# A change to a kernel

A Trainium2 kernel in raw Bass. Each change is traced through the code before it is run; then its result is given, and at the end why.

## The inputs

From the reference program:

~~~python
kernel_name = 'mk_xattn_ffn_d4_seqx_r4_756ab0'
~~~

The reference program's inputs, by name, type and shape:

~~~text
x: float32 [16, 256, 256]
ctx_2048: float32 [16, 256, 512]
itok_Bx1_68_817: int32 [16, 1]
mask_BxS2_if0: int32 [16, 256]
mask_BxS2_ik0: int32 [16, 256]
mask_BxS2_fk1: float32 [16, 256]
L0_xattn_b: float32 [256]
L0_ffn_router_w: float32 [256, 8]
L0_ffn_w1: float32 [8, 256, 1024]
L0_ffn_w2: float32 [8, 1024, 256]
L0_ffn_bias: float32 [1, 1, 256]
L1_xattn_W_in: float32 [256, 256]
L1_xattn_b_in: float32 [256]
L1_xattn_g_res: float32 [256]
L1_xattn_g_init: float32 [512]
L1_ffn_gate_w: float32 [8, 256]
L1_ffn_w_gate: float32 [8, 256, 352]
L1_ffn_w_up: float32 [8, 256, 352]
L1_ffn_w_down: float32 [8, 352, 256]
L1_ffn_sw_gate: float32 [256, 352]
L1_ffn_sw_up: float32 [256, 352]
L1_ffn_sw_down: float32 [352, 256]
L1_ffn_shared_gate_w: float32 [1, 256]
L2_xattn_b: float32 [1]
L2_ffn_n1_w: float32 [256]
L2_ffn_n2_w: float32 [256]
L2_ffn_wq: float32 [256, 256]
L2_ffn_wk: float32 [256, 256]
L2_ffn_wv: float32 [256, 256]
L2_ffn_wo: float32 [256, 256]
L2_ffn_qn_w: float32 [16]
L2_ffn_kn_w: float32 [16]
L2_ffn_gate_w: float32 [4, 256]
L2_ffn_e0_up: float32 [512, 256]
L2_ffn_e0_down: float32 [256, 512]
L2_ffn_e1_w1: float32 [512, 256]
L2_ffn_e1_w2: float32 [512, 256]
L2_ffn_e1_down: float32 [256, 512]
L2_ffn_e2_l1: float32 [512, 256]
L2_ffn_e2_l2: float32 [512, 512]
L2_ffn_e2_l3: float32 [512, 512]
L2_ffn_e2_l4: float32 [256, 512]
L2_ffn_e3_down: float32 [256, 256]
L2_ffn_e3_up: float32 [512, 256]
L2_ffn_e3_out: float32 [256, 512]
L3_xattn_W_src: float32 [512, 512]
L3_xattn_b_src: float32 [512]
L3_xattn_W_tgt: float32 [256, 256]
L3_xattn_b_tgt: float32 [256]
L3_xattn_W_out: float32 [256, 512]
L3_xattn_b_out: float32 [256]
L3_ffn_weight: float32 [256, 256]
L3_ffn_bias: float32 [256]
~~~

## The kernel

This version passes the check below. Parts that the changes do not touch are left out, as marked.

~~~python
from contextlib import ExitStack
import numpy as np
import concourse.bass as bass
from concourse import mybir
P = 128
F32 = mybir.dt.float32
BF16 = mybir.dt.bfloat16
I32 = mybir.dt.int32
U32 = mybir.dt.uint32
ALU = mybir.AluOpType
ACT = mybir.ActivationFunctionType
AX = mybir.AxisListType
# ... lines 13 to 58 left out
class Norm:
# ... lines 60 to 188 left out
    def on_vector(self, dve, before=lambda dve, q: None, after=lambda dve: None):
# ... lines 190 to 229 left out
    def root(self, pool, which, q):
        if which == 0 or self.double:
            g = slice(q * self.GQ, (q + 1) * self.GQ)
            if self.given is None:
                pool.wait_ge(self.root_in[which], q + 1)
            elif which == 1:
                pool.wait_ge(self.root_in[which], 1)
            self.nc.gpsimd.tensor_tensor(out=(self.rstd, self.rstd2)[which][:, g],
                                         in0=(self.sq, self.sq2)[which][:, g], in1=self.g.mhalf[:, 0:self.GQ],
                                         op=ALU.pow).then_inc(self.roots[which], 1)
    def on_pool(self, pool, before=lambda pool, q: None):
        if self.given is not None:
            self.root(pool, 0, 3)
            self.root(pool, 1, 3)
# ... lines 244 to 252 left out
        self.root(pool, 0, 0)
        before(pool, 2)
        self.root(pool, 0, 1)
        self.root(pool, 1, 0)
        before(pool, 3)
        self.root(pool, 0, 2)
        self.root(pool, 1, 1)
        self.root(pool, 0, 3)
        self.root(pool, 1, 2)
        self.root(pool, 1, 3)
# ... lines 263 to 292 left out
    def hi_part(self, act, n):
        act.wait_ge(self.t_turned, n + 1)
        self.nc.scalar.activation(self.turned[0][:, :, n * S:(n + 1) * S],
                                  self.ps[n % 4][:, :, :, :].rearrange("p k u q -> p k (u q)"), ACT.Copy
                                  ).then_inc(self.t_hi, 1)
    def on_scalar(self, act):
        if self.by_act:
            for q in range(self.NQ):
# ... lines 301 to 303 left out
                for n in range(q * self.GQ // TB, (q + 1) * self.GQ // TB):
                    self.hi_part(act, n)
# ... lines 306 to 311 left out
        for n in range(NT // TB if self.turned else 0):
            if n and n % (self.GQ // TB) == 0:
                self.odd_tiles(act, n // (self.GQ // TB) + 1)
            self.hi_part(act, n)
# ... lines 316 to 334 left out
def attention_stage(nc, g, name, heads, kv, q_res, out_res, keys=None, causal=False, clears=(), moments=None):
    dh = D // heads
    rows = 1024 // heads
    per = P // rows
# ... lines 339 to 360 left out
    with Stage(nc, name) as st:
        kvb = st.sb("kv", [P, 2, TB, 2 * D])
        qs = [st.sb(f"qs{i}", [P, TB, heads, rows], F16) for i in range(2)]
        ks = [st.sb(f"ks{i}", [P, TB, heads, rows], F16) for i in range(2)]
# ... lines 365 to 410 left out
        with nc.Block() as block:
            @block.sync
            def _(sp):
# ... lines 414 to 432 left out
                for j, i, n in slots():
# ... lines 434 to 447 left out
                    if i == COPY_AT and 0 <= h < NH:
                        sp.wait_ge(nm_rows, h + 1)
                        for a in range(per):
                            row = a * rows + aux + 2
# ... lines 452 to 459 left out
            def _(pool):
# ... lines 461 to 527 left out
                for j, i, n in slots():
# ... lines 529 to 541 left out
                    if moments is not None and i == 0 and j >= 15 and j % 8 == 7 and j // 8 < Norm.NQ + 1:
                        moments.root(pool, j // 8 - 1)
                    if moments is not None and moments.double and i == 0 and j >= 17 and j % 8 == 1 and j // 8 < Norm.NQ + 1:
                        moments.root(pool, j // 8 - 2, 1)
            @block.tensor
            def _(pe):
                pe.wait_ge(consts, n_consts)
                def score(n, u):
                    h = n // HALF
                    j, r0 = n % HALF // per, n % per * rows
# ... lines 552 to 558 left out
                    m = pe.matmul(S_ps[n % SB][:, s_at[u]:s_at[u] + key_to[u]],
                                  qT[h // 2 % (RING // 2)][r0:r0 + rows, h % 2 * 4 + j, u * P:u * P + P],
                                  kT[h % RING][r0:r0 + rows, j, 0:key_to[u]], start=True, stop=True)
                    if u == TB - 1:
                        m.then_inc(scored, 1)
                def scoreT(n, u):
                    h = n // HALF
                    j, r0 = n % HALF // per, n % per * rows
# ... lines 567 to 571 left out
                    m = pe.matmul(ST_ps[n % 2][:, t_at[u]:t_at[u] + S - query_from[u]],
                                  kT[h % RING][r0:r0 + rows, j, u * P:u * P + P],
                                  qT[h // 2 % (RING // 2)][r0:r0 + rows, h % 2 * 4 + j, query_from[u]:S], start=True, stop=True)
# ... lines 575 to 623 left out
                for j, i, n in slots():
# ... lines 625 to 637 left out
                    if i in TURN_K_AT and 0 <= j + 2 < NH:
                        turn_keys(j + 2, TURN_K_AT.index(i))
# ... lines 640 to 751 left out
def load_stage(nc, g, io):
    with Stage(nc, "load") as st:
# ... lines 754 to 765 left out
        with nc.Block() as block:
# ... lines 767 to 784 left out
            def _(pool):
# ... lines 786 to 795 left out
                for q in range(3):
                    moments.root(pool, q)
# ... lines 798 to 869 left out
class Router:
    def __init__(self, g, w, experts, c, kind, shared=False, to=None):
        self.g, self.w, self.E, self.c, self.kind, self.shared, self.to = g, w, experts, c, kind, shared, to
        self.n_cols = experts + (1 if shared else 0)
        self.n = 0
    def place(self, st, banks=None):
# ... lines 876 to 889 left out
        if self.to is not None:
# ... lines 891 to 906 left out
    def fill(self, pool):
        nc, E = self.g.nc, self.E
        nc.gpsimd.iota(self.order_i[:, :], pattern=[[-1, E]], base=E, channel_multiplier=0).then_inc(self.consts, 1)
        if self.to is None:
# ... lines 911 to 937 left out
    def rank(self, pe):
        if self.to is None:
# ... lines 940 to 948 left out
    def banks_read(self, pe):
# ... lines 950 to 952 left out
        if self.to is not None:
# ... lines 954 to 960 left out
    def copy_ranks(self, act):
        if self.to is None:
# ... lines 963 to 982 left out
    def choose(self, dve):
# ... lines 984 to 986 left out
        sgate, c, to = self.sgate, self.c, self.to
# ... lines 988 to 1009 left out
        if self.to is not None:
            for i in range(2):
                nc.vector.tensor_copy(self.oh_b[i][:, :, :], oh[i][:, :, :]).then_inc(self.oh_done, 1)
        if self.shared:
# ... lines 1014 to 1016 left out
            yield from self.then(dve, nc.vector.tensor_scalar(c[:, :, 0 if to is not None else E], sgate[:, :], 1.0 / WS, None, ALU.mult))
    def assign(self, dve):
        nc, E, kind, to, c = self.g.nc, self.E, self.kind, self.to, self.c
        pr, tmp, cand, oh, pw, rs, order = self.pr, self.tmp, self.cand, self.oh, self.pw, self.rs, self.order
        if to is not None:
# ... lines 1022 to 1031 left out
        if to is not None:
# ... lines 1033 to 1040 left out
            else:
# ... lines 1042 to 1058 left out
                yield from self.then(dve, nc.vector.tensor_scalar(to.weight_row[:, :], expert[:, :], lane[:, 0:1], None,
                                             ALU.add))
            for i in range(2):
# ... lines 1062 to 1076 left out
                if kind == "capacity":
# ... lines 1078 to 1080 left out
                    yield from self.then(dve, nc.vector.tensor_copy(to.read_row[i][:, :], slot[:, :]))
# ... lines 1082 to 1084 left out
                    yield from self.then(dve, nc.vector.tensor_copy(to.write_row[i][:, :], slot[:, :]))
                else:
                    yield from self.then(dve, nc.vector.tensor_copy(to.read_row[i][:, :], slot[:, :]))
                    yield from self.then(dve, nc.vector.tensor_copy(to.write_row[i][:, :], slot[:, :]))
                nc.vector.tensor_scalar(to.weight[i][:, :], pw[i][:, :], 1.0 / WS, None, ALU.mult).then_inc(self.assigned, 1)
# ... lines 1090 to 1094 left out
def choose_stage(nc, name, router, hi, lo):
    with Stage(nc, name) as st:
        router.L = st.ps("L", [P, NT, router.n_cols])
        with nc.Block() as block:
# ... lines 1099 to 1108 left out
            def _(dve):
                router.split(dve)
                for _ in router.choose(dve):
                    pass
# ... lines 1113 to 1133 left out
class Piece:
    def __init__(self, mat, slot, n, src, dst, cols, rows):
        self.mat, self.slot, self.n = mat, slot, n
        self.src, self.dst, self.cols, self.rows = src, dst, cols, rows
def experts_stage(nc, g, name, hi, lo, c, experts, rows_out=None, packed=None, send=None, bias=None, moments=None, pack=None, pour=None, raw=None, router=None):
# ... lines 1139 to 1211 left out
    with Stage(nc, name) as st:
# ... lines 1213 to 1243 left out
        if send is not None:
            send.place(st)
        if moments is not None:
            moments.place(st)
        if pack is not None:
            pack.place(st)
# ... lines 1250 to 1277 left out
        with nc.Block() as block:
            @block.sync
            def _(sp):
# ... lines 1281 to 1329 left out
                if pack is not None:
                    pack.begin_move(sp)
                    pack.load(sp, 0)
                    pack.load(sp, 1)
                    for e in range(pack.experts):
                        pack.store(sp, e)
                        if e + 2 < pack.experts:
                            pack.load(sp, e + 2)
                    pack.end_move(sp)
# ... lines 1339 to 1343 left out
            def _(pool):
# ... lines 1345 to 1348 left out
                if pack is not None:
                    pack.fill(nc)
                if router is not None and send is not None:
                    pool.wait_ge(router.assigned, 2)
                if send is not None:
                    send.send(nc, pool)
# ... lines 1355 to 1357 left out
                for q in range(Norm.NQ - 1 if moments is not None else 0):
                    moments.root(pool, q)
# ... lines 1360 to 1462 left out
            def _(act):
                def convert(k):
# ... lines 1465 to 1468 left out
                    nc.scalar.activation(wh[p.n % 2][0:p.rows, p.dst:p.dst + p.cols],
                                         wf[p.slot][0:p.rows, p.src:p.src + p.cols], ACT.Copy, scale=WS
# ... lines 1471 to 1486 left out
                for un in plan:
# ... lines 1488 to 1490 left out
                    if un.l < len(experts[un.n].hidden):
                        for f, (f0, fn) in enumerate(lay.chunks):
# ... lines 1493 to 1498 left out
                            if send is not None:
                                send.hi_part(nc, act)
                    else:
                        for t in range(un.at - un.n * tiles, un.at - un.n * tiles + gt):
                            if t < len(later):
                                convert(later[t])
                            if send is not None:
                                send.hi_part(nc, act)
                        if pack is not None and un.a == 0:
                            pack.hi_part(act, un.i)
                    copy(next_block(un))
            @block.vector
            def _(dve):
                def convert(k):
                    p = pieces[k]
                    dve.wait_ge(w_hi, k + 1)
                    nc.vector.scalar_tensor_tensor(wl[p.n % 2][0:p.rows, p.dst:p.dst + p.cols],
                                                   wf[p.slot][0:p.rows, p.src:p.src + p.cols], WS,
                                                   wh[p.n % 2][0:p.rows, p.dst:p.dst + p.cols],
# ... lines 1518 to 1522 left out
                if router is not None:
                    for _ in router.choose(dve):
                        pass
                assigning = router.assign(dve) if router is not None else iter(())
                def assign(most):
                    for _ in range(most):
                        next(assigning, None)
                for un in plan:
                    ex, a = experts[un.n], un.a
                    lay, later = layer_of(un), of_expert[un.n + 1]
                    if router is not None and send is None and un is first_down:
                        assign(100)
                    if un.l < len(ex.hidden):
                        for f, (f0, fn) in enumerate(lay.chunks):
# ... lines 1537 to 1549 left out
                            if un is not plan[0]:
                                assign(STEPS)
                            if send is not None:
                                send.lo_part(nc, dve)
                        continue
                    for u in range(gt):
# ... lines 1556 to 1573 left out
                        assign(STEPS)
                        if send is not None:
                            send.lo_part(nc, dve)
                    if pack is not None and a == 0:
                        pack.lo_part(dve, un.i)
# ... lines 1579 to 1582 left out
class Moments:
# ... lines 1584 to 1625 left out
    def root(self, pool, q, which=0):
        g = self.quarter(q)
        pool.wait_ge(self.root_in[which], q + 1)
        self.nc.gpsimd.tensor_tensor(out=(self.rstd, self.rstd2)[which][:, g], in0=(self.sq, self.sq2)[which][:, g],
                                     in1=self.g.mhalf[:, 0:self.GQ], op=ALU.pow).then_inc(self.roots[which], 1)
def linear_stage(nc, g, name, parts, cols, post, held, gained=False, begin=None, prepare=None, finish=None, moments=None):
    wf, gain_sb, vec = held
    KT = sum(w for _, _, w in parts)
    with Stage(nc, name) as st:
# ... lines 1635 to 1640 left out
        with nc.Block() as block:
# ... lines 1642 to 1650 left out
            def _(pool):
                for t in range(NT if prepare is not None else 0):
                    prepare(pool, t).then_inc(prepared, 1)
                    if moments is not None and t % Norm.GQ == 7 and t // Norm.GQ:
                        moments.root(pool, t // Norm.GQ - 1)
                for q in range(Norm.NQ - 1 if moments is not None and prepare is None else 0):
                    moments.root(pool, q)
# ... lines 1658 to 1696 left out
def ready(st, mats, gain=None, vector=None, cols=None):
    rows = sum(m.shape[0] for m in mats)
    a, b = cols or (0, mats[0].shape[1])
    wf = st.sb("ready_w", [P, rows // P, b - a])
# ... lines 1701 to 1717 left out
class Depool:
# ... lines 1719 to 1782 left out
    def root(self, pool, q):
        pool.wait_ge(self.means, q + 1)
        v = slice(q * self.GROUP * TB, (q + 1) * self.GROUP * TB)
        self.g.nc.gpsimd.tensor_tensor(out=self.rstd[:, v], in0=self.ss[:, v], in1=self.g.mhalf[:, v], op=ALU.pow
                                       ).then_inc(self.roots, 1)
# ... lines 1788 to 1922 left out
def qkv_stage(nc, g, name, hi, lo, wf, q_gain, k_gain, q, k_rows, kv, xin):
    HEADS, dh, QT, QN, AHEAD = 16, D // 16, 4, NT // 4, 3
    scale = dh ** -0.5
    with Stage(nc, name) as st:
# ... lines 1927 to 1941 left out
        with nc.Block() as block:
            @block.sync
            def _(sp):
# ... lines 1945 to 1947 left out
                rows = kv.rearrange("b (u p) n -> (b u) p n", p=P)
# ... lines 1949 to 1953 left out
                for t in range(NT):
                    sp.wait_ge(v_left, t + 1)
                    sp.dma_start(rows[t, :, D:2 * D], vb[t % 4][:, :]).then_inc(v_kept[t % 4], 16)
# ... lines 1957 to 1982 left out
            def _(act):
                nc.scalar.activation(wh[:, :, :], wf[:, :, :], ACT.Copy, scale=WS).then_inc(w_hi, 1)
                def root(n):
                    act.wait_ge(mean_set, n + 1)
                    v = slice(n * QT, (n + 1) * QT)
                    nc.scalar.activation(rt[:, v, :], ms[:, v, :], ACT.Sqrt).then_inc(rooted, 1)
                for t in range(NT):
# ... lines 1990 to 2001 left out
                    if t % QT == 0 and n:
                        root(n - 1)
                root(QN - 1)
# ... lines 2005 to 2066 left out
def fp8_stage(nc, g, io, xn, out):
    GQ = 8
    with Stage(nc, "fp8") as st:
# ... lines 2070 to 2087 left out
        pick, rows = st.sb("pick", [P, P], BF16), st.sb("rows", [P, D], BF16)
# ... lines 2089 to 2091 left out
        with nc.Block() as block:
# ... lines 2093 to 2103 left out
            def _(pool):
                nc.gpsimd.tensor_copy(ident_b[:, :], g.ident[:, :]).then_inc(ident_set, 1)
                nc.gpsimd.memset(pick[:, :], 0.0).then_inc(row_set, 1)
                nc.gpsimd.memset(rows[:, :], 0.0).then_inc(row_set, 1)
# ... lines 2108 to 2115 left out
            def _(dve):
# ... lines 2117 to 2121 left out
                nc.vector.tensor_reduce(mx[:, 0:1], xn[:, :, :].rearrange("p t d -> p (t d)"), AX.X, ALU.max,
# ... lines 2123 to 2152 left out
                for r in range(3):
                    at = slice(32 * r, 32 * r + 1)
                    then(nc.vector.tensor_copy(part_b[:, :], bias[:, :]))
                    then(nc.vector.tensor_copy(rows[at, :], part_b[at, :]))
# ... lines 2157 to 2175 left out
            def _(pe):
                pe.wait_ge(ident_set, 1)
                pe.wait_ge(w_rounded, 1)
                for t in range(NT + 1):
# ... lines 2180 to 2187 left out
                    if t:
# ... lines 2189 to 2194 left out
                        pe.matmul(Y[b % 2][:, 0:D], pick[:, :], rows[:, :], start=True, stop=False)
# ... lines 2196 to 2200 left out
            def _(act):
                act.wait_ge(scl_set, 1)
                def scale(q):
                    if q >= 2:
                        act.wait_ge(rounded, q - 1)
                    nc.scalar.activation(y[q % 2][:, :, :], xn[:, q * GQ:(q + 1) * GQ, :], ACT.Copy,
# ... lines 2207 to 2223 left out
class Send:
    GQ, BEHIND, EVERY = 4, 11, 6
    def __init__(self, xn, to, rows, ring=NT // GQ, behind=BEHIND, every=EVERY):
        self.xn, self.to, self.rows = xn, to, rows
        self.at_hi = self.at_lo = 0
        self.ring, self.behind, self.every = ring, behind, every
    def place(self, st):
        self.parts = st.sb("parts", [P, self.ring * self.GQ, 2 * D], F16)
        self.s_hi, self.s_lo = st.sem("s_hi"), st.sem("s_lo")
        self.sent = [st.sem(f"sent{r}") for r in range(self.ring)]
    def place_of(self, t):
        return t % (self.ring * self.GQ)
    def part_at(self, slot):
        k = slot - self.behind
        if k < self.ring:
            return k
        k -= self.ring - 1
        return self.ring - 1 + k // self.every if k % self.every == 0 else -1
    def hi_parts(self, nc, act):
        for t in range(0, NT, self.GQ):
            nc.scalar.activation(self.parts[:, t:t + self.GQ, 0:D], self.xn[:, t:t + self.GQ, :], ACT.Copy
                                 ).then_inc(self.s_hi, 1)
    def hi_part(self, nc, act):
        k, G = self.part_at(self.at_hi), self.GQ
        self.at_hi += 1
        if 0 <= k < NT // G:
            if k >= self.ring:
                act.wait_ge(self.sent[k % self.ring], k // self.ring * 2 * G * 16)
            a = self.place_of(k * G)
            nc.scalar.activation(self.parts[:, a:a + G, 0:D], self.xn[:, k * G:(k + 1) * G, :], ACT.Copy
                                 ).then_inc(self.s_hi, 1)
    def lo_part(self, nc, dve):
        k, G = self.part_at(self.at_lo), self.GQ
        self.at_lo += 1
        if 0 <= k < NT // G:
            dve.wait_ge(self.s_hi, k + 1)
            a = self.place_of(k * G)
            nc.vector.tensor_tensor(self.parts[:, a:a + G, D:2 * D], self.xn[:, k * G:(k + 1) * G, :],
                                    self.parts[:, a:a + G, 0:D], ALU.subtract).then_inc(self.s_lo, 1)
    def lo_parts(self, nc, dve):
        for t in range(0, NT, self.GQ):
            dve.wait_ge(self.s_hi, t // self.GQ + 1)
            nc.vector.tensor_tensor(self.parts[:, t:t + self.GQ, D:2 * D], self.xn[:, t:t + self.GQ, :],
                                    self.parts[:, t:t + self.GQ, 0:D], ALU.subtract).then_inc(self.s_lo, 1)
    def send(self, nc, pool, between=lambda t: None):
        for t in range(NT):
            between(t)
            if t % self.GQ == 0:
                pool.wait_ge(self.s_lo, t // self.GQ + 1)
            for i in range(2):
                nc.gpsimd.indirect_dma_start(
                    self.rows[:, :], bass.IndirectOffsetOnAxis(ap=self.to.write_row[i][:, t:t + 1], axis=0),
                    self.parts[:, self.place_of(t), :], None, bounds_check=self.rows.shape[0] - 1, oob_is_err=False
                ).then_inc(self.sent[t // self.GQ % self.ring], 16)
        for r in range(self.ring):
            pool.wait_ge(self.sent[r], 2 * NT * 16 // self.ring)
def dispatch_stage(nc, name, send, pack, depool, router):
    G = depool.GROUP
    EVERY = B // G // pack.experts
    with Stage(nc, name) as st:
        send.place(st)
        pack.place(st)
        depool.place(st)
        router.R_ps, router.T_ps = [v[:, :, :].rearrange("p u n -> p (u n)") for v in depool.V]
        with nc.Block() as block:
            @block.sync
            def _(sp):
                depool.vectors(sp)
                for b in range(2 * G):
                    depool.fetch(sp, b)
                pack.begin_move(sp)
                pack.load(sp, 0)
                for b in range(2 * G, depool.RING):
                    depool.fetch(sp, b)
                pack.load(sp, 1)
                for q in range(B // G):
                    for b in range(q * G, (q + 1) * G):
                        depool.fetch(sp, b + depool.RING)
                    if q % EVERY == EVERY - 1:
                        e = q // EVERY
                        pack.store(sp, e)
                        if e + 2 < pack.experts:
                            pack.load(sp, e + 2)
                    for b in range(G):
                        depool.store(sp, (q - 1) * G - 1 + b)
                for b in range((B // G - 1) * G - 1, B):
                    depool.store(sp, b)
                pack.end_move(sp)
                depool.all_stored(sp)
# ... lines 2313 to 2326 stand in the diff
                        pack.hi_part(act, b // (G * EVERY))
                depool.keep(act, B - 1)
# ... lines 2329 to 2362 stand in the diff
                router.rank(pe)
                pe.wait_ge(router.rank_copies, 2)
                depool.on_tensor(pe)
class Project:
    RING = 4
    def __init__(self, ctx, w, bias, out, mask):
        self.ctx, self.w, self.bias, self.out, self.mask = ctx, w, bias, out, mask
    def place(self, st, g):
        KC, N = DC // P, 2 * D
        self.g = g
        self.wf = st.sb("c_wf", [P, KC, N])
        self.wh, self.wl = st.sb("c_wh", [P, KC, N], F16), st.sb("c_wl", [P, KC, N], F16)
        self.bf, self.bh = st.sb("c_bf", [P, N]), st.sb("c_bh", [P, N], F16)
        self.brow, self.ones = st.sb("c_brow", [P, N], F16), st.sb("c_ones", [P, P], F16)
        self.scale = st.sb("c_scale", [P, NT])
        self.cb = [st.sb(f"c_cb{i}", [P, TB, DC]) for i in range(3)]
        self.hi = [st.sb(f"c_hi{i}", [P, KC, P], F16) for i in range(self.RING)]
        self.lo = [st.sb(f"c_lo{i}", [P, KC, P], F16) for i in range(self.RING)]
        self.kv = [st.sb(f"c_kv{i}", [P, N]) for i in range(4)]
        self.T = [st.ps(f"c_T{i}", [P, KC, P]) for i in range(2)]
        self.Q = [st.ps(f"c_Q{i}", [P, N]) for i in range(2)]
        self.b_zero, self.b_in, self.w_in = st.sem("c_b_zero"), st.sem("c_b_in"), st.sem("c_w_in")
        self.w_hi, self.ready = st.sem("c_w_hi"), st.sem("c_ready")
        self.ctx_in = [st.sem(f"c_ctx_in{i}") for i in range(3)]
        self.turned, self.hi_done, self.lo_done = st.sem("c_turned"), st.sem("c_hi_done"), st.sem("c_lo_done")
        self.multiplied, self.left = st.sem("c_multiplied"), st.sem("c_left")
        self.stored = [st.sem(f"c_stored{i}") for i in range(4)]
    def on_sync(self, sp):
        sp.dma_start(self.wf[:, :, :], self.w.rearrange("(k p) f -> p k f", p=P)).then_inc(self.w_in, 16)
        sp.wait_ge(self.b_zero, 1)
        for r in range(2):
            sp.dma_start(self.bf[32 * r:32 * r + 1, :], self.bias.rearrange("(o a) -> o a", o=1)
                         ).then_inc(self.b_in, 16)
        dst = self.out.rearrange("b (u p) n -> (b u) p n", p=P)
        for t in range(NT + 6):
            if t % TB == 0 and t // TB < B:
                b = t // TB
                if b >= 3:
                    sp.wait_ge(self.turned, (b - 2) * TB)
                sp.dma_start(self.cb[b % 3][:, :, :], self.ctx[b, :, :].rearrange("(t p) d -> p t d", p=P)
                             ).then_inc(self.ctx_in[b % 3], 16)
            s = t - 6
            if s >= 0:
                sp.wait_ge(self.left, s + 1)
                sp.dma_start(dst[s, :, :], self.kv[s % 4][:, :]).then_inc(self.stored[s % 4], 16)
        for i in range(4):
            sp.wait_ge(self.stored[i], NT // 4 * 16)
    def on_tensor(self, pe):
        KC, N = DC // P, 2 * D
        def turn(t):
            if t % TB == 0:
                pe.wait_ge(self.ctx_in[t // TB % 3], (t // TB // 3 + 1) * 16)
            if t >= 2:
                pe.wait_ge(self.hi_done, t - 1)
                pe.wait_ge(self.lo_done, t - 1)
            for k in range(KC):
                m = pe.transpose(self.T[t % 2][:, k, :], self.cb[t // TB % 3][:, t % TB, k * P:k * P + P],
                                 self.g.ident[:, :])
            m.then_inc(self.turned, 1)
        def multiply(t):
            pe.wait_ge(self.lo_done, t + 1)
            if t >= 2:
                pe.wait_ge(self.left, t - 1)
            hi, lo, q = self.hi[t % self.RING], self.lo[t % self.RING], self.Q[t % 2]
            pe.matmul(q[:, :], self.ones[:, :], self.brow[:, :], start=True, stop=False)
            for x, v in ((hi, self.wh), (hi, self.wl), (lo, self.wh)):
                for k in range(KC):
                    m = pe.matmul(q[:, :], x[:, k, :], v[:, k, :], start=False, stop=(x is lo and k == KC - 1))
            m.then_inc(self.multiplied, 1)
        for t in range(NT + 2):
            if t < NT:
                turn(t)
            if t == 0:
                pe.wait_ge(self.ready, 4)
            if t >= 2:
                multiply(t - 2)
    def on_scalar(self, act):
        nc = self.g.nc
        act.wait_ge(self.w_in, 16)
        nc.scalar.activation(self.wh[:, :, :], self.wf[:, :, :], ACT.Copy, scale=WS).then_inc(self.w_hi, 1)
# ... lines 2443 to 2474 left out
    def lo_part(self, dve, t):
        dve.wait_ge(self.hi_done, t + 1)
        self.g.nc.vector.tensor_tensor(self.lo[t % self.RING][:, :, :], self.T[t % 2][:, :, :],
                                       self.hi[t % self.RING][:, :, :], ALU.subtract).then_inc(self.lo_done, 1)
def combine_stage(nc, g, name, to, rows, norm, project=None, fetch=()):
    NB = 8
    with Stage(nc, name) as st:
# ... lines 2482 to 2487 left out
        with nc.Block() as block:
# ... lines 2489 to 2499 left out
            def _(pool):
                def gather(pool, q):
                    for n in range(q * 2 * norm.GQ, (q + 1) * 2 * norm.GQ):
                        if n >= NB:
                            pool.wait_ge(added, n - NB + 1)
                        nc.gpsimd.indirect_dma_start(
                            yb[n % NB][:, :], None, rows[:, :],
                            bass.IndirectOffsetOnAxis(ap=to.read_row[n % 2][:, n // 2:n // 2 + 1], axis=0)
# ... lines 2508 to 2510 left out
            def _(dve):
                if project is not None:
                    project.begin_vector(dve)
                def add(dve, q):
                    if project is not None and q == 1:
                        project.lo_part(dve, 6)
                        project.lo_part(dve, 7)
                    elif project is not None and q > 1:
                        project.lo_part(dve, 8 * q - 2)
                        project.lo_part(dve, 8 * q - 1)
                    for n in range(q * 2 * norm.GQ, (q + 1) * 2 * norm.GQ):
# ... lines 2522 to 2524 left out
                        if project is not None and n % 16 >= 5 and n % 2:
                            project.lo_part(dve, 8 * q + (n % 16 - 5) // 2)
# ... lines 2527 to 2529 left out
                        nc.vector.scalar_tensor_tensor(g.x[:, t, :], yb[n % NB][:, :],
                                                       to.weight[n % 2][:, t:t + 1], g.x[:, t, :],
# ... lines 2532 to 2544 left out
                def after(dve):
                    if project is not None:
                        project.lo_part(dve, 30)
                        project.lo_part(dve, 31)
# ... lines 2549 to 2559 left out
class Pack:
# ... lines 2561 to 2563 left out
        self.places, self.cols = [], 0
        for a, b in mats:
            self.places.append(self.cols)
            self.cols += -(-a // P) * b
        self.n_dma = sum((a // P > 0) + (a % P > 0) for a, _ in mats)
    def place(self, st):
        self.wf = [st.sb(f"pk_wf{i}", [P, self.cols]) for i in range(2)]
        self.wp = [st.sb(f"pk_wp{i}", [P, 2 * self.cols], F16) for i in range(2)]
        self.w_in = [st.sem(f"pk_in{i}") for i in range(2)]
        self.stored = [st.sem(f"pk_stored{i}") for i in range(2)]
        self.w_hi, self.w_lo, self.zeroed = st.sem("pk_hi"), st.sem("pk_lo"), st.sem("pk_zeroed")
    def fill(self, nc):
        rest = self.mats[-1][1]
        for v in self.wf:
            nc.gpsimd.memset(v[:, self.cols - rest:self.cols], 0.0).then_inc(self.zeroed, 1)
    def begin_move(self, sp):
        sp.wait_ge(self.zeroed, 2)
    def load(self, sp, e):
        if e >= 2:
            sp.wait_ge(self.w_lo, e - 1)
        wf, w_in = self.wf[e % 2], self.w_in[e % 2]
        for (a, b), at, load in zip(self.mats, self.places, self.loads):
            src, full = load(self.first + e), a // P
            sp.dma_start(wf[:, at:at + full * b].rearrange("p (k f) -> p k f", f=b),
                         src[0:full * P, :].rearrange("(k p) f -> p k f", p=P)).then_inc(w_in, 16)
            if a % P:
                sp.dma_start(wf[0:a % P, at + full * b:at + (full + 1) * b], src[full * P:a, :]
                             ).then_inc(w_in, 16)
    def store(self, sp, e):
        sp.wait_ge(self.w_lo, e + 1)
        at = (self.first + e) * P
        sp.dma_start(self.packed[at:at + P, :], self.wp[e % 2][:, :]).then_inc(self.stored[e % 2], 16)
    def end_move(self, sp):
        for i in range(2):
            sp.wait_ge(self.stored[i], self.experts // 2 * 16)
    def hi_part(self, act, e):
        act.wait_ge(self.w_in[e % 2], (e // 2 + 1) * self.n_dma * 16)
        if e >= 2:
            act.wait_ge(self.stored[e % 2], e // 2 * 16)
        self.nc.scalar.activation(self.wp[e % 2][:, 0:self.cols], self.wf[e % 2][:, :], ACT.Copy, scale=WS
                                  ).then_inc(self.w_hi, 1)
    def lo_part(self, dve, e):
        dve.wait_ge(self.w_hi, e + 1)
        self.nc.vector.scalar_tensor_tensor(self.wp[e % 2][:, self.cols:2 * self.cols], self.wf[e % 2][:, :], WS,
                                            self.wp[e % 2][:, 0:self.cols], ALU.mult, ALU.subtract
                                            ).then_inc(self.w_lo, 1)
class Shared:
    pass
def split_input(nc, g, own, name, fetch):
    hi, lo = own.sb("hi", [P, KD, NT * P], F16), own.sb("lo", [P, KD, NT * P], F16)
    with Stage(nc, name) as st:
        xn = st.sb("xn", [P, NT, D])
        norm_stage(nc, name + "n", Norm(nc, g, g.x, xn, turned=(hi, lo), fetch=fetch, given=True))
    return hi, lo
def at_expert(weights):
    return lambda n: weights[bass.ds(n, 1), :, :].rearrange("o i f -> (o i) f")
GATED_MATS = [(D, F1), (D, F1), (F1, D)]
def gated_weights(io):
    return [lambda e, w=w: io["L1_ffn_" + w][e, :, :] for w in ("w_gate", "w_up", "w_down")]
def router_columns(st, router, shared=None):
    E = router.shape[1]
    w = st.sb("router", [P, KD, E + (shared is not None)])
    fetch = [(w[:, :, 0:E], router.rearrange("(k p) e -> p k e", p=P))]
    if shared is not None:
        fetch.append((w[:, :, E:E + 1], shared.rearrange("(k p) e -> p k e", p=P)))
    return w, fetch
def capacity_layer(nc, g, io, deps):
    n_rows, rows = g.rows0.shape[0], g.rows0
    results = nc.dram_tensor("results0", (n_rows, D), F32).ap()
    to = g.to[0]
    with Stage(nc, "l0q") as tmp:
        xn = tmp.sb("xn", [P, NT, D])
        router = Router(g, None, E0, None, "capacity", to=to)
        router.place(tmp)
        with Stage(nc, "l0h") as turned:
            hi, lo = turned.sb("hi", [P, KD, NT * P], F16), turned.sb("lo", [P, KD, NT * P], F16)
            w, fetch = router_columns(turned, io["L0_ffn_router_w"])
            router.w = w
            with nc.allow_non_contiguous_dma(reason="a router's few columns"):
                norm_stage(nc, "l0gn", Norm(nc, g, g.x, xn, turned=(hi, lo), fetch=fetch, given=True))
# ... lines 2644 to 2650 stand in the diff
    return results
def gated_layer(nc, g, io):
    n_rows, rows = g.rows1.shape[0], g.rows1
    results = nc.dram_tensor("results1", ((BLOCKS - 1) * BT, D), F32).ap()
    to = g.to[1]
    with Stage(nc, "l1q") as tmp:
        xn = tmp.sb("xn", [P, NT, D])
        with Stage(nc, "l1h") as turned:
            hi, lo = turned.sb("hi", [P, KD, NT * P], F16), turned.sb("lo", [P, KD, NT * P], F16)
            c = turned.sb("c", [P, NT, 1])
            w, fetch = router_columns(turned, io["L1_ffn_gate_w"], io["L1_ffn_shared_gate_w"])
            with nc.allow_non_contiguous_dma(reason="a router's few columns"):
                norm_stage(nc, "l1gn", Norm(nc, g, g.x, xn, turned=(hi, lo), fetch=fetch, given=True))
            router = Router(g, w, E1, c, "normed", shared=True, to=to)
            shared = Expert([Layer(D, F1, ACT.Silu, gated=True)], 0,
                            [lambda n, w=w: io["L1_ffn_" + w] for w in ("sw_gate", "sw_up", "sw_down")])
            experts_stage(nc, g, "l1s", hi, lo, c, [shared], send=Send(xn, to, rows, ring=4), router=router,
                          pack=Pack(nc, g.packed, GATED_MATS, gated_weights(io), E1 // 2, E1 // 2))
    ex = Expert([Layer(D, F1, ACT.Silu, gated=True)], 0, [None] * 3)
    experts_stage(nc, g, "l1e", None, None, to.weight_row, [ex] * (BLOCKS - 1), rows_out=results, packed=g.packed,
                  raw=rows)
    return results
def self_layer(nc, g, io):
    MASKED = 64
    kv = nc.dram_tensor("self_kv", (B, S, 2 * D), F32).ap()
    with Stage(nc, "l2o") as outer:
        xin = outer.sb("xin", [P, NT, D])
        with Stage(nc, "l2i") as own:
            q = own.sb("q", [P, NT, D])
            with Stage(nc, "l2j") as tmp:
                k_all = tmp.sb("k", [P, NT, D])
                hi, lo = tmp.sb("hi", [P, KD, NT * P], F16), tmp.sb("lo", [P, KD, NT * P], F16)
                wf, gains = tmp.sb("wf", [P, KD, 3 * D]), tmp.sb("gains", [P, KD])
                fetch = [(wf[:, :, i * D:(i + 1) * D], io["L2_ffn_" + w].rearrange("(k p) f -> p k f", p=P))
                         for i, w in enumerate(("wq", "wk", "wv"))]
                fetch.append((gains[:, :], io["L2_ffn_n1_w"].rearrange("(k p) -> p k", p=P)))
                def gained(pool, fetched):
                    pool.wait_ge(fetched, 16 * len(fetch))
                    for k in range(KD):
                        nc.gpsimd.tensor_scalar(wf[:, k, :], wf[:, k, :], gains[:, k:k + 1], None, ALU.mult)
                with nc.allow_non_contiguous_dma(reason="a small vector, turned once"):
                    norm_stage(nc, "l2m", Norm(nc, g, g.x, k_all, kind="ln_rms2", turned=(hi, lo), fetch=fetch,
                                               given=True, finish=gained))
                qkv_stage(nc, g, "l2q", hi, lo, wf, io["L2_ffn_qn_w"], io["L2_ffn_kn_w"], q, k_all, kv, xin)
            renew_semaphores(nc)
            attention_stage(nc, g, "l2s", 16, kv, q, q, causal=True)
            with Stage(nc, "l2f") as tmp:
                hi, lo = tmp.sb("hi", [P, KD, NT * P], F16), tmp.sb("lo", [P, KD, NT * P], F16)
                held, fetch = ready(tmp, [io["L2_ffn_wo"]], cols=(MASKED, D))
                turn_stage(nc, g, "l2u", q, hi, lo, fetch)
                linear_stage(nc, g, "l2w", [(hi, lo, KD)], D - MASKED, add_to(nc, xin, MASKED), held,
                             moments=Moments(nc, g, xin, kind="rms"))
        hi, lo = outer.sb("hi", [P, KD, NT * P], F16), outer.sb("lo", [P, KD, NT * P], F16)
        w, fetch = router_columns(outer, io["L2_ffn_gate_w"])
        with Stage(nc, "l2y") as own:
            xr = own.sb("xr", [P, NT, D])
            with nc.allow_non_contiguous_dma(reason="a router's few columns"):
                norm_stage(nc, "l2k", Norm(nc, g, xin, xr, kind="rms", turned=(hi, lo), fetch=fetch, given=True,
                                           gain=io["L2_ffn_n2_w"].rearrange("(o d) -> o d", o=1)))
        c = outer.sb("c", [P, NT, E2])
        def mats(*names):
            out = [lambda n, w=w: io["L2_ffn_" + w] for w in names[:-1]]
            return out + [lambda n, w=names[-1]: io["L2_ffn_" + w][:, MASKED:D]]
        G, W = ACT.Gelu, F2
        experts = [
            Expert([Layer(D, W, G)], MASKED, mats("e0_up", "e0_down")),
            Expert([Layer(D, W, ACT.Silu, gated=True)], MASKED, mats("e1_w1", "e1_w2", "e1_down")),
            Expert([Layer(D, W, G), Layer(W, W, G), Layer(W, W, G)], MASKED, mats("e2_l1", "e2_l2", "e2_l3", "e2_l4")),
            Expert([Layer(D, D, G), Layer(D, W, G)], MASKED, mats("e3_down", "e3_up", "e3_out")),
        ]
        experts_stage(nc, g, "l2e", hi, lo, c, experts, moments=Moments(nc, g, g.x), pour=xin,
                      router=Router(g, w, E2, c, "normed_eps"))
def projected_layer(nc, g, io, kv):
    HEADS = 8
    with Stage(nc, "l3o") as own:
        held, fetch = ready(own, [io["L3_xattn_W_tgt"]], vector=io["L3_xattn_b_tgt"])
        hi, lo = split_input(nc, g, own, "l3i", fetch)
        renew_semaphores(nc)
        with Stage(nc, "l3q") as tmp:
            q = tmp.sb("q", [P, NT, D])
# ... lines 2731 to 2748 left out
def build(nc, io, out):
    g = Shared()
    with Stage(nc, "all") as st:
# ... lines 2752 to 2759 left out
        g.rows0 = nc.dram_tensor("rows0", (2 * E0 * CAP, 2 * D), F16).ap()
        g.rows1 = nc.dram_tensor("rows1", (BLOCKS * BT, 2 * D), F16).ap()
        g.packed = nc.dram_tensor("packed", (E1 * P, 2 * sum(-(-a // P) * b for a, b in GATED_MATS)), F16).ap()
        g.to = [Dispatch(st, "first"), Dispatch(st, "second", blocks=True)]
# ... lines 2764 to 2767 left out
        with Stage(nc, "l0x") as own:
            xn = own.sb("xn", [P, NT, D])
            norm_stage(nc, "l0n", Norm(nc, g, g.x, xn, scale=0.25, live=0, given=True))
            attention_stage(nc, g, "l0a", 16, io["ctx_2048"], xn, None, keys=0, clears=(g.rows0, g.rows1),
# ... lines 2772 to 2776 left out
        with Stage(nc, "l1x") as own:
# ... lines 2778 to 2780 left out
            with Stage(nc, "l1y") as tmp:
                xn = tmp.sb("xn", [P, NT, D])
                fetch.append((deps[:, :, :], pooled.rearrange("b (u p) n -> p (b u) n", p=P)))
                combine_stage(nc, g, "l1n", g.to[0], results,
                              Norm(nc, g, g.x, xn, kind="ln_rms", turned=(hi, lo), by_act=True), fetch=fetch)
# ... lines 2786 to 2792 left out
        with Stage(nc, "l2x") as own:
            xn = own.sb("xn", [P, NT, D])
            combine_stage(nc, g, "l2n", g.to[1], results, Norm(nc, g, g.x, xn, scale=32 ** -0.5, live=1, halved=False),
                          Project(io["ctx_2048"], io["L3_xattn_W_src"], io["L3_xattn_b_src"], proj_kv, g.mask))
            attention_stage(nc, g, "l2a", 8, io["ctx_2048"], xn, None, keys=1,
# ... lines 2798 to 2803 left out
        with Stage(nc, "l3f") as own:
            xn = own.sb("xn", [P, NT, D])
            norm_stage(nc, "l3g", Norm(nc, g, g.x, xn, given=True))
            fp8_stage(nc, g, io, xn, out)
# ... lines 2808 to 2817 left out
def declare(nc, inputs):
    arrays, io = {}, {}
    for name, a in laid_out(inputs).items():
        arrays[f"in_{name}"] = a
        io[name] = nc.dram_tensor(f"in_{name}", a.shape, mybir.dt.from_np(a.dtype), kind="ExternalInput").ap()
# ... lines 2823 to 2832 left out
~~~

## The check

Each version is built for the chip and then run in the instruction-level simulator with its race detector on. The run must end, and the outputs must be finite and agree with the reference within bounds. A version can fail by a data race, a semaphore race, a deadlock, NaN or inf, wrong values, a read of memory that it has not written, or a refusal by the build. The simulator fills memory that was never written with NaN and refuses most reads of bytes that still belong to an earlier tile. The race detector takes semaphore waits and drains, with what follows from them, as order. Queue order serves between TensorE's matmuls and transposes, except in the row-tile case below; on another engine it does not order a compute instruction's write after an earlier compute instruction's read, whatever the distance. It also counts as data races, when nothing orders them, two engines on one PSUM bank and 32-partition quadrant, reads included; two matmuls from different row tiles of one tiling mode into one bank and quadrant; and two Pool instructions in which different Q7 cores both read or both write the same 16 partitions, the cores being counted from each operand's start partition. A wait on an engine's compute instruction covers its earlier compute instructions. Most reads of SBUF or PSUM bytes last written under another tensor's name are refused, padding included.

## Change 1, to the kernel above

~~~diff
--- before.py
+++ after.py
@@ -2313,14 +2313,13 @@
             @block.scalar
             def _(act):
                 router.copy_ranks(act)
-                for _ in range(send.ring):
-                    send.hi_part(nc, act)
+                send.hi_part(nc, act)
                 for b in range(2 * G):
                     depool.square(act, b)
                 for b in range(B):
                     if b:
                         depool.keep(act, b - 1)
-                        send.hi_part(nc, act)
+                    send.hi_part(nc, act)
                     depool.keep_state(act, b)
                     depool.square(act, b + 2 * G)
                     if b % (G * EVERY) == 0:
@@ -2329,34 +2328,34 @@
             @block.vector
             def _(dve):
                 depool.begin_vector(dve)
-                for _ in router.assign(dve):
-                    pass
-                for _ in range(send.ring):
-                    send.lo_part(nc, dve)
                 depool.mark(dve, 0)
                 depool.mark(dve, 1)
                 depool.mean(dve, 0)
                 depool.mean(dve, 1)
+                for _ in router.assign(dve):
+                    pass
+                send.lo_part(nc, dve)
                 for b in range(B):
                     q = b // G
-                    if b:
-                        send.lo_part(nc, dve)
                     depool.mark(dve, b + 2)
                     depool.plugs(dve, b)
                     if b % G == 1 and q:
                         depool.mean(dve, q + 1)
                     depool.scale(dve, b)
+                    send.lo_part(nc, dve)
                     if b % (G * EVERY) == G * EVERY - 1:
                         pack.lo_part(dve, b // (G * EVERY))
             @block.gpsimd
             def _(pool):
                 pack.fill(nc)
                 depool.begin_pool(pool)
+                for q in range(2):
+                    depool.root(pool, q)
                 pool.wait_ge(router.assigned, 2)
-                roots_at = [3, 5, 8, 11, 14, 17, 20, 23]
+                roots_at = [5, 12, 18, 23, 27, 31]
                 def between(t):
                     if t in roots_at:
-                        depool.root(pool, roots_at.index(t))
+                        depool.root(pool, 2 + roots_at.index(t))
                 send.send(nc, pool, between)
             @block.tensor
             def _(pe):
@@ -2644,7 +2643,7 @@
             choose_stage(nc, "l0r", router, hi, lo)
         pack = Pack(nc, g.packed, GATED_MATS, gated_weights(io), 0, E1 // 2)
         depool = Depool(g, io["ctx_2048"], io["mask_BxS2_if0"], io["L1_xattn_g_init"][0:D], io["L1_xattn_b_in"], deps)
-        dispatch_stage(nc, "l0d", Send(xn, to, rows, ring=4, behind=0, every=2), pack, depool, router)
+        dispatch_stage(nc, "l0d", Send(xn, to, rows, ring=4, behind=0, every=1), pack, depool, router)
     ex = Expert([Layer(D, F0, ACT.Gelu_apprx_tanh)], 0, [at_expert(io["L0_ffn_w1"]), at_expert(io["L0_ffn_w2"])])
     experts_stage(nc, g, "l0e", None, None, None, [ex] * E0, rows_out=results,
                   bias=io["L0_ffn_bias"].rearrange("a b d -> (a b) d"), raw=rows)
~~~

### Trace

1. The hunks in order.
 - ACT prologue: `for _ in range(send.ring)` becomes one `send.hi_part`. In the b loop `hi_part` now also runs at b=0. Touches `parts`, `s_hi`, `sent`.
 - DVE prologue: `router.assign` moves behind `mark(0)`, `mark(1)`, `mean(0)`, `mean(1)`, and four `lo_part` calls become one. In the loop `lo_part` moves behind `scale(b)` and also runs at b=0. Touches `parts`, `s_lo`, `means`, `assigned`.
 - Pool: roots 0 and 1 run before `wait_ge(router.assigned, 2)`. The other six run at t = 5, 12, 18, 23, 27, 31. Touches `rstd`, `roots`.
 - `Send(..., every=1)` instead of 2.

2. Sizes. `lo_part(dve, 31)` in combine implies NT=32, so `NT // GQ` is 8 parts. The old list holds 8 roots, and the new one 2+6, so B//G=8. `b % G == 1` needs G above 1; G=2, B=16, TB=2 fits, and is used below.

3. Does every part still occur once? `part_at` with behind=0, ring=4, every=1: slots 0..3 give 0..3. Slot 4 has k=4-3=1 and gives 3+1=4; slot 7 gives 7; slot 8 gives 8, rejected by `0 <= k < NT // G`. ACT calls 1+16=17 times and DVE 1+16=17 times, so part 0 comes in the prologue and part b+1 at trip b, through part 7 at b=6. Both counters agree; nothing is skipped or doubled.

4. Is a ring slot overwritten while being sent? Part 4 at ACT b=3 takes place 0 and waits `sent[0] >= 4//4*2*4*16 = 128`. Tiles 0..3 issue 8 DMAs of +16, exactly 128, so the value means every one has landed. The next increments of `sent[0]` come from tiles 16..19, after `s_lo >= 5`, which needs `lo_part` 4, which needs `s_hi >= 5`, which follows that wait. No later increment can fill the count, so the Trainium skill's warning about DMAs sharing one semaphore does not bite. The low half is written by DVE after `s_hi`, hence after the same wait. The final wait per slot is 2*32*16/4 = 256, equal to 16 DMAs of 16.

5. Can the start deadlock? Pool runs `root(0)`, waiting `means >= 1`, before any send. DVE now issues `mean(0)` and `mean(1)` before `assign`, so they need ACT squares of batches 0..3. ACT reaches those after `copy_ranks` and `hi_part` 0, and part 0 has no `sent` wait. PE's `rank` feeds `copy_ranks`; its one-hot input `oh_done` is incremented in `choose`, a stage earlier. The bodies of `rank`, `copy_ranks`, `mark` and `mean` are left out; no printed line makes the rank copies wait for `assign`. SP starts with `vectors` and the first 2G=4 fetches. The chain closes on printed lines.

6. Does the steady loop close a cycle? DVE `scale(b)` plausibly needs root b//2.
 - Batches 0..3: roots 0 and 1 precede the sends, so `scale(0)` does not wait for `assigned` or any tile.
 - Part 1 is ready after `scale(0)` and ACT's `hi_part` at b=0; tile 4 waits `s_lo >= 2`.
 - t=5, root 2, waits for mean 2, at DVE b=3 before that trip's `scale` and `lo_part`. Mean 2 needs squares 4 and 5, at ACT b=0 and b=1.
 - Before it, DVE b=2 waits in `lo_part` 3 for ACT b=2, which has no `sent` wait.
 - Part 4 at ACT b=3 needs tiles 0..3 only, before the first root in the list.
 - Part 5 at ACT b=4 needs tiles 4..7, so root 2, so mean 2 at DVE b=3. That mean precedes `lo_part` 4, and part 4 at ACT b=3 does not depend on it.
 - `scale(4)` needs root 2, and the tiles 0..4 before it need only parts 0 and 1.

7. The later trips.
 - Root 3, t=12: tiles 0..11 need parts 0..2 (DVE through b=1), and mean 3 is at b=5. Part 6 at ACT b=5 needs tiles 8..11, before that root. Part 7 at ACT b=6 needs tiles 12..15, so root 3, so mean 3 at DVE b=5. `scale(6)` at b=6 needs the same root.
 - Root 4, t=18: mean 4 at b=7, parts through 4; needed at b=8.
 - Root 5, t=23: mean 5 at b=9, part 5; needed at b=10.
 - Root 6, t=27: mean 6 at b=11; needed at b=12.
 - Root 7, t=31: mean 7 at b=13; needed at b=14.
 Each mean comes earlier on DVE than the scale needing its root, and each tile's part earlier still. Order 2..7 is rising, and `2 + index` covers each root once, so `roots` counts in order.

8. Does ACT's `keep(b-1)` ahead of `hi_part` tie back? It needs PE's batch b-1, hence `scale(b-1)`, issued on DVE in the earlier trip before that trip's `lo_part`. It cannot wait on the `lo_part` that waits for this ACT trip. `pack.lo_part` at the end of a DVE trip waits for `pack.hi_part`, called at the group's first trip. SP's stores and loads keep their order.

9. `router.R_ps` and `T_ps` are views of `depool.V`. Could depooling overwrite ranks before `assign` reads them, now that marks and means come first? PE waits `rank_copies >= 2` before `depool.on_tensor`, and `copy_ranks` is ACT's first work, so the copies precede any reuse. That `assign` reads the copies is in left-out lines; `scale(0)` still follows `assign` on DVE.

10. Do removed waits matter? `begin_vector` used to be followed by `assign`, whose `then` calls wait; now `mark` and `mean` come straight after it. The Trainium skill says the DVE drain does not make same-engine read-after-write safe, so an implicit dependence on those waits would race. The bodies are left out, so no fault is shown. The old `lo_part` waits fell in the loop only at b=2, 4, 6, 8, so `mark`, `scale` and `plugs` could not rest on them in every trip.

11. Is the Pool move safe by itself? `root` waits on `means`, and its operands have the shapes and memory it had before. `wait_ge(assigned, 2)` still precedes the scatters that read `write_row`; each `assigned` increment ends an iteration i after its `write_row` copy.

12. Weighing. Slots, counts and root positions fit together, with no cycle found. The riskiest moved access is the rewrite of `parts` place 0 at ACT b=3, closed by `act.wait_ge(self.sent[k % self.ring], k // self.ring * 2 * G * 16)`. What remains is the unseen dependence in step 10. The forecast is a pass.

Verdict before the run: it passes the check (chance of passing: 82 in 100).

### Result

The version passed the check. It also gave the right result on a Trainium2 chip.

## Why change 1 passed

A near version deadlocked:

~~~text
DeadlockException: Deadlock detected!
simulate(): machine quiescent with 5 timeline(s) still parked — deadlock:
  Core 0: DVE is stuck at I-7115 (EventSemaphore, just before kernel.py:1919): l0d_p_roots (Sem159) is 7 and must be >= 8. Everything found on this core that adds to it has run; PL I-7340 (TensorTensor, kernel.py:1786) is the last in program order.
  Core 0: ACT is stuck at I-6711 (EventSemaphore, just before kernel.py:1845): l0d_p_stepped (Sem161) is 14 and must be >= 15. PE I-7635 (Matmult, kernel.py:1811) would add 1, but comes 3 instructions after I-7632, where PE is stuck; 1 more instruction would add to it.
[cut]
~~~

From that version to this one:

~~~diff
--- before.py
+++ after.py
@@ -2353,5 +2353,5 @@
                     depool.root(pool, q)
                 pool.wait_ge(router.assigned, 2)
-                roots_at = [5, 12, 18, 24, 29, 34]
+                roots_at = [5, 12, 18, 23, 27, 31]
                 def between(t):
                     if t in roots_at:
~~~

The risk is Pool's placement of the depool roots. Two are issued before `pool.wait_ge(router.assigned, 2)`, and the other six fire only when `between(t)` meets their entry, inside `for t in range(NT)` with NT=32, so t ends at 31. `roots_at = [5, 12, 18, 23, 27, 31]` has all six entries in range, and `depool.root(pool, 2 + roots_at.index(t))` gives roots 2 to 7, eight in all.

The near version's last entry is 34, which no t reaches. Five entries fire, so `l0d_p_roots` stops at 2+5 = 7. The message says so: it "is 7 and must be >= 8" and everything that adds to it has run. DVE is likely in `depool.scale(dve, 14)`. PE then lacks its scaled batch, so `l0d_p_stepped` stays at 14 and ACT waits for 15. The rule is the code's own: a list entry that no t meets removes an increment silently.

The positions also avoid a cycle. Root 7 at t=31 needs mean 7, which DVE issues at b=13, before the scale at b=14. The tiles before it need parts up to 7, ready at b=6. Ring reuse is held by `act.wait_ge(self.sent[k % self.ring], k // self.ring * 2 * G * 16)`.

The trace in hindsight. The forecast was right. Steps 6 and 7 decided it: step 6 takes t=5 and step 7 the other five positions to t=31, and with step 2's 2+6 they give every root once. The trace did not say that an entry of 32 or more would be dropped, which is what the near version shows. Step 2's guess of G=2 and B=16 agrees with the message: roots wanted at 8, stepped stopped at 14. Steps 5, 6, 9 and 10 rested on the left-out bodies of `mark`, `mean`, `scale` and `copy_ranks`. The pass settles for the simulator the doubt in step 10 about `mark` following `begin_vector` directly; the separate chip run gave the right result.

To carry over. When work is hung on chosen trips of a loop by a list of indices, check that each entry lies inside the loop's range, and count the resulting increments against the highest value waited for.
